# A change to a kernel

A Trainium2 kernel in raw Bass. Each change is traced through the code before it is run; then its result is given, and at the end why.

## The inputs

From the reference program:

~~~python
kernel_name = 'mk_cond_resid_d4_seqx_r4_7ab9fc'
~~~

The reference program's inputs, by name, type and shape:

~~~text
x: float32 [4, 512, 512]
cond_2048: float32 [4, 512]
L0_cond_W_ih: float32 [512, 1536]
L0_cond_W_hh: float32 [512, 1536]
L0_cond_b_ih: float32 [1536]
L0_cond_b_hh: float32 [1536]
L1_cond_coupling: float32 [512, 512]
L1_cond_bias: float32 [512]
L2_cond_rms_weight: float32 [512]
L2_cond_Wk: float32 [512, 512]
L2_cond_Wo: float32 [512, 512]
L2_cond_ln_gamma: float32 [512]
L2_cond_ln_beta: float32 [512]
~~~

## The kernel

This version passes the check below. Parts that the changes do not touch are left out, as marked.

~~~python
import math
import concourse.bass as bass
from concourse import mybir
from contextlib import ExitStack
fp32 = mybir.dt.float32
fp16 = mybir.dt.float16
i32 = mybir.dt.int32
ALU = mybir.AluOpType
ACT = mybir.ActivationFunctionType
AX = mybir.AxisListType
B, T, D = 4, 512, 512
P = 128
K = D // P
KB = K * B
G3 = 3 * K
GC = G3 * B
DT, EPS, ALPHA, BETA, CLAMP = 0.01, 0.08, 0.7, 0.8, 20.0
STEP = [DT / 2, DT / 2, DT, DT / 6]
REST = ALPHA / BETA
LINEAR = [-3.0 * (1 + 1 / STEP[0]), -3.0, -3.0, -3.0 - 6 / DT]
BLOCKS, L2_EPS = 8, 1e-6
BLOCK = T // BLOCKS
def recovery_sums():
    def vec(p=0.0, q1=0.0, q2=0.0, q3=0.0, q4=0.0):
        return [p, q1, q2, q3, q4]
    def lin(*terms):
        return [sum(c * v[i] for c, v in terms) for i in range(5)]
    p1 = vec(p=1)
    q = [vec(q1=1), vec(q2=1), vec(q3=1), vec(q4=1)]
    def slope(qs, ps):
        return lin((EPS, qs), (-EPS * BETA, ps))
# ... lines 32 to 38 left out
    pn = lin((1, p1), (DT / 6, d1), (DT / 3, d2), (DT / 3, d3), (DT / 6, d4))
# ... lines 40 to 43 left out
HALVES = 2
HK, HC = K // HALVES, KB // HALVES
GATE_ORDER = list(range(2 * K, 3 * K)) + list(range(0, 2 * K))
GATES_AFTER = [range(0, K), range(K, 2 * K), range(2 * K, G3), range(0)]
CHUNKS = T // P
GROUPS = CHUNKS * G3
def build(nc, x, cond, W_ih, W_hh, b_ih, b_hh, coupling, fhn_bias, rms_w, Wk, Wo, ln_g, ln_b, out):
    ctx = ExitStack()
    with ctx:
        def sb(name, shape, dt=fp32):
            return ctx.enter_context(nc.sbuf_tensor(name, shape, dt))
        def ps(name, shape, dt=fp32):
            return ctx.enter_context(nc.psum_tensor(name, shape, dt))
        def sem(name):
            return ctx.enter_context(nc.semaphore(name))
        xT_all = sb("xT", [P, T + 1, K, B])
        xT = xT_all[:, 1:T + 1, :, :]
# ... lines 61 to 67 left out
        NS = KB + 2 * G3 + K
# ... lines 69 to 89 left out
        q1plain = sb("q1plain", [P, KB])
# ... lines 91 to 93 left out
        phat = sb("phat", [P, KB])
        x1 = sb("x1", [P, 2, KB])
        uscaled = sb("uscaled", [P, KB])
        uhat = sb("uhat", [P, KB])
        drive0 = sb("drive0", [P, KB])
        pn = sb("pn", [P, KB])
        pterm = sb("pterm", [P, 4, KB])
        sums = sb("sums", [P, 4, KB])
        qterm = sb("qterm", [P, 4, 4, KB])
        scol = sb("scol", [P, KB])
        bhat = sb("bhat", [P, KB])
        clampc = sb("clampc", [P, 2])
        clampq = sb("clampq", [P, 3])
        bank = 512
        psum = ps("psum", [P, 8 * bank])
        def triple(first, stride):
            return psum[:, first:first + 3 * stride].rearrange("p (s c) -> p s c", c=stride)
        half = bank // 2
        def in_halves(ap):
            return ap.rearrange("p (a c) -> p a c", a=HALVES)
        COPIES = 4
        def copies_in(ap):
            return ap.rearrange("p a b -> p (a b)").unsqueeze(1).broadcast_to([P, COPIES, 2 * B])
        def copies_out(first, stride, between):
            return psum[:, first:first + 2 * stride].rearrange("p (s c) -> p s c", c=stride)[
                :, :, 0:COPIES * between].rearrange("p s (r c) -> p r s c", c=between)
# ... lines 120 to 124 left out
        Z_AT, Z_STRIDE = 4 * bank + 112, 400
# ... lines 126 to 145 left out
        def take(at, n):
            return space[:, at * D:(at + n) * D]
# ... lines 148 to 159 left out
        NB = B * BLOCKS
# ... lines 161 to 188 left out
        scales_ready, w_hi = sem("scales_ready"), sem("w_hi")
        whh_ready = sem("whh_ready")
        xT_ready, cpl_ready, tanh0_ready = sem("xT_ready"), sem("cpl_ready"), sem("tanh0_ready")
        h_parts, gibase_ready = sem("h_parts"), sem("gibase_ready")
        nr_mm, z_mm, nr_sum, z_sum = sem("nr_mm"), sem("z_mm"), sem("nr_sum"), sem("z_sum")
        r_ready, z_ready, gated_ready, narg_ready = sem("r_ready"), sem("z_ready"), sem("gated_ready"), sem("narg_ready")
        cand_ready, hdiff_ready, zdiff_ready = sem("cand_ready"), sem("hdiff_ready"), sem("zdiff_ready")
        h_ready, h_hi = sem("h_ready"), sem("h_hi")
        t_parts = [[sem(f"t_parts{s}{a}") for a in "ab"] for s in range(4)]
        stage_mm = [[sem(f"stage_mm{s}{a}") for a in "ab"] for s in range(4)]
        stage_sum = [[sem(f"stage_sum{s}{a}") for a in "ab"] for s in range(4)]
        tanh_ready = [[sem(f"tanh_ready{s}{a}") for a in "ab"] for s in range(4)]
        sq_ready = [sem(f"sq_ready{s}") for s in range(4)]
        qterm_ready = [sem(f"qterm_ready{s}") for s in range(4)]
        pterm_ready, clipped_ready = sem("pterm_ready"), sem("clipped_ready")
        cub_ready = [sem(f"cub_ready{s}") for s in range(4)]
        base_ready = [sem(f"base_ready{s}") for s in range(4)]
        sums_ready = [sem(f"sums_ready{s}") for s in range(4)]
        q1_ready, q1plain_ready, pn_ready = sem("q1_ready"), sem("q1plain_ready"), sem("pn_ready")
        x1_ready, uscaled_ready, uhat_ready = sem("x1_ready"), sem("uscaled_ready"), sem("uhat_ready")
        phat_ready, sums0_ready = sem("phat_ready"), sem("sums0_ready")
        drive0_ready, x2_ready = sem("drive0_ready"), sem("x2_ready")
        out_sem = [sem(f"out_sem{i}") for i in range(2 * K)]
        in_mats, in_rows = sem("in_mats"), sem("in_rows")
# ... lines 213 to 226 left out
        def _(sp):
            def load_x(i):
                sp.dma_start(xrow[:, i % 2, :, :], x[:, i * P:(i + 1) * P, :].rearrange("b p d -> p b d")).then_inc(in_x[i % 2], 16)
# ... lines 230 to 235 left out
            sp.dma_start(c_row, coupling.rearrange("(n p) k -> p n k", p=P)).then_inc(in_c, 16)
            for i in range(2, CHUNKS):
                sp.wait_ge(turned, B * (i - 1))
                load_x(i)
            sp.wait_ge(turned, B * CHUNKS)
            sp.dma_start(grid.rearrange("p b d -> p (b d)"),
                         cond.rearrange("b d -> (b d)").unsqueeze(0).broadcast_to([P, B * D])).then_inc(in_rows, 16)
            for dst, src in ((rms_row, rms_w), (gamma_row, ln_g), (beta_row, ln_b), (query_row, cond[1])):
                sp.dma_start(dst, src.unsqueeze(0).broadcast_to([P, D])).then_inc(in_rows, 16)
            sp.wait_ge(gi_mm, GROUPS)
            sp.dma_start(wk_row, Wk.rearrange("(n p) d -> p n d", p=P)).then_inc(in_mats, 16)
            sp.dma_start(wo_row, Wo.rearrange("(n p) d -> p n d", p=P)).then_inc(in_mats, 16)
            for e in range(B * K):
                sp.wait_ge(final_ready, e + 1)
                sp.dma_start(out[e // K, (e % K) * P:(e % K + 1) * P, :], normed[:, e // K % 2, e % K, :]).then_inc(out_sem[e % (2 * K)], 16)
            for place in range(2 * K):
                sp.wait_ge(out_sem[place], 16 * (B // 2))
        @block.gpsimd
        def _(pool):
            pool.memset(ident[:, :], 0.0).then_inc(ident_raw, 1)
            pool.wait_ge(ident_raw, 1)
            pool.affine_select(out=ident[:, :], in_=ident[:, :], compare_op=ALU.not_equal, fill=1.0, base=0,
                               pattern=[[-1, P]], channel_multiplier=1).then_inc(ident_ready, 1)
            pool.iota(feature[:, :], pattern=[[-P, K]], base=0, channel_multiplier=-1,
                      allow_small_or_imprecise_dtypes=True)
            pool.wait_ge(amax_ready, 3)
            pool.partition_all_reduce(amaxa[:, :], amax[:, :], P, bass.bass_isa.ReduceOp.max).then_inc(amax_all, 1)
            pool.wait_ge(phat_ready, 1)
            def next_drive(v, t_next):
                pool.wait_ge(h_ready, v)
                if t_next >= 2:
                    pool.wait_ge(x2_ready, t_next - 1)
                pool.tensor_tensor(x1[:, t_next % 2, :], xT_all[:, t_next + 1, :, :].rearrange("p k b -> p (k b)"), h[:, :],
                                   ALU.add).then_inc(x1_ready, 1)
                pool.wait_ge(uscaled_ready, v)
                pool.tensor_tensor(uhat[:, :], uscaled[:, :], bhat[:, :], ALU.add).then_inc(uhat_ready, 1)
            def first_drive(v):
                pool.wait_ge(uhat_ready, v)
                pool.wait_ge(phat_ready, v)
                pool.tensor_tensor(drive0[:, :], uhat[:, :], phat[:, :], ALU.subtract).then_inc(drive0_ready, 1)
            def new_x(t):
                pool.wait_ge(q1plain_ready, t + 1)
                pool.tensor_tensor(xT[:, t, :, :].rearrange("p k b -> p (k b)"), x1[:, t % 2, :], q1plain[:, :],
                                   ALU.add).then_inc(x2_ready, 1)
            pool.wait_ge(whh_ready, 1)
            pool.wait_ge(cpl_ready, 1)
            next_drive(1, 0)
            first_drive(1)
            def step(t):
                now, tail = t + 1, t + 2
                pool.wait_ge(pterm_ready, now)
                pool.tensor_tensor(pterm[:, 0:3, :], pterm[:, 0:3, :],
                                   uhat[:, :].unsqueeze(1).broadcast_to([P, 3, KB]), ALU.add).then_inc(sums0_ready, 1)
                pool.wait_ge(qterm_ready[0], now)
                pool.wait_ge(sums0_ready, now)
                pool.tensor_tensor(sums[:, :, :], pterm[:, :, :], qterm[:, 0, :, :], ALU.add).then_inc(sums_ready[0], 1)
                if t >= 1:
                    new_x(t - 1)
                for s in (1, 2):
                    pool.wait_ge(qterm_ready[s], now)
                    pool.wait_ge(sums_ready[s - 1], now)
                    pool.tensor_tensor(sums[:, s:4, :], sums[:, s:4, :], qterm[:, s, s:4, :],
                                       ALU.add).then_inc(sums_ready[s], 1)
                    if s == 1 and tail <= T:
                        next_drive(tail, now)
                if tail <= T:
                    pool.wait_ge(qterm_ready[3], now)
                    pool.wait_ge(sums_ready[2], now)
                    pool.tensor_tensor(pn[:, :], sums[:, 3, :], qterm[:, 3, 3, :], ALU.add).then_inc(pn_ready, 1)
                    pool.wait_ge(pn_ready, now)
                    pool.tensor_scalar(phat[:, :], pn[:, :], clampc[:, 0:1], clampc[:, 1:2],
                                       ALU.min, ALU.max).then_inc(phat_ready, 1)
                    first_drive(tail)
            for t in range(T):
                step(t)
            new_x(T - 1)
            pool.wait_ge(gi_mm, GROUPS)
            pool.memset(onerow[:, :], 1.0)
            pool.memset(pick[:, :, :], 0.0).then_inc(pick_ready, 1)
            pool.wait_ge(pick_ready, 1)
            pool.affine_select(out=pick[:, :, :], in_=pick[:, :, :], compare_op=ALU.not_equal, fill=1.0, base=0,
                               pattern=[[-1, B], [0, P]], channel_multiplier=1).then_inc(pick_ready, 1)
            for b in range(B):
                for n in range(K):
                    e = b * K + n
                    pool.wait_ge(y_ready, e + 1)
                    pool.tensor_tensor(x2s[b % 2][:, n, :], x2s[b % 2][:, n, :], beta_row, ALU.add).then_inc(shifted_ready, 1)
        @block.scalar
        def _(act):
            for src, at, n in ((cond.rearrange("b (k p) -> (b k) p", p=P), 0, KB),
                               (b_ih.rearrange("(n p) -> n p", p=P), KB, G3),
                               (b_hh.rearrange("(n p) -> n p", p=P), KB + G3, G3),
                               (fhn_bias.rearrange("(n p) -> n p", p=P), KB + 2 * G3, K)):
                act.dma_start(small[at:at + n, :], src).then_inc(in_small, 16)
            def turn_x(i):
                for b in range(B):
                    e = i * B + b
                    act.wait_ge(turned, e + 1)
                    act.activation(xT[:, i * P:(i + 1) * P, :, b].rearrange("p t k -> p k t"),
                                   bounce[e % 4].rearrange("p (k t) -> p k t", k=K), ACT.Copy).then_inc(xT_ready, 1)
            def keep_inputs(i, tiles):
                for n in tiles:
                    g = i * G3 + n
                    act.wait_ge(gi_mm, g + 1)
                    act.activation(gi[:, i * P:(i + 1) * P, n, :], gbank[g % 4].rearrange("p (t b) -> p t b", b=B),
                                   ACT.Identity, bias=bias3[:, 2, n:n + 1]).then_inc(gi_ready, 1)
            turn_x(0)
            act.wait_ge(consts_ready, 1)
            for i in range(CHUNKS):
                if i == CHUNKS - 1:
                    act.wait_ge(whh_ready, 1)
                keep_inputs(i, range(0, 2 * K))
                if i + 1 < CHUNKS:
# ... lines 349 to 363 left out
            def gate_input(v, read):
                if read is not None:
                    act.wait_ge(z_sum, read)
                act.activation(rz_base.rearrange("p a (n b) -> p a n b", b=B),
                               gi[:, v - 1, 0:2 * K, :].rearrange("p (a n) b -> p a n b", a=2), ACT.Copy,
                               scale=k_prod).then_inc(gibase_ready, 1)
            def sigmoid_r(v):
                act.wait_ge(nr_sum, v)
                act.activation(rz[:, 0:KB], gates[:, KB:2 * KB], ACT.Sigmoid, scale=k_gate).then_inc(r_ready, 1)
            def sigmoid_z(v):
                act.wait_ge(z_sum, v)
                act.activation(rz[:, KB:2 * KB], gates[:, 2 * KB:3 * KB], ACT.Sigmoid, scale=k_gate).then_inc(z_ready, 1)
            def candidate(v):
                act.wait_ge(narg_ready, v)
                act.activation(cand[:, :], narg[:, :], ACT.Tanh).then_inc(cand_ready, 1)
            def h_high(v, made):
                act.wait_ge(h_ready, made)
                act.activation(hpart[:, :, 0, :], h[:, :].rearrange("p (k b) -> p k b", b=B), ACT.Copy,
                               scale=k_h).then_inc(h_hi, 1)
            for v in (1, 2):
                gate_input(v, v - 1 if v > 1 else None)
                sigmoid_r(v)
                candidate(v)
# ... lines 387 to 392 left out
            def stage_terms(s):
                for r in range(s + 1, 4):
                    ins = act.activation(in_halves(qterm[:, s + 1, r, :]), qt, ACT.Copy, scale=STEP[s] * sums_of[r][s + 2])
                ins.then_inc(qterm_ready[s + 1], 1)
            def first_terms(v):
                act.wait_ge(phat_ready, v)
                for r in range(4):
                    ins = act.activation(pterm[:, r, :], phat[:, :], ACT.Copy, scale=sums_of[r][0])
                ins.then_inc(pterm_ready, 1)
                act.wait_ge(q1_ready, v)
                for r in range(4):
                    ins = act.activation(qterm[:, 0, r, :], q1[:, :], ACT.Copy, scale=STEP[3] * sums_of[r][1])
                ins.then_inc(qterm_ready[0], 1)
            def scaled_drive(v):
                act.wait_ge(x1_ready, v)
                act.activation(uscaled[:, :], x1[:, (v - 1) % 2, :], ACT.Copy, scale=k_c).then_inc(uscaled_ready, 1)
            first_terms(1)
            scaled_drive(1)
            def step(t):
                now, tail, gru = t + 1, t + 2, t + 3
                for s in range(4):
                    for a in range(HALVES):
                        act.wait_ge(stage_sum[s][a], now)
                        arg = qt[:, a, :] if s < 3 else qnext[:, a * HC:(a + 1) * HC]
                        act.activation(tpart[:, (s + 1) % 2, a * HK:(a + 1) * HK, 0, :], arg.rearrange("p (k b) -> p k b", b=B),
                                       ACT.Tanh, scale=k_stage[s])
                        act.activation(tfull[:, a * HC:(a + 1) * HC], arg, ACT.Tanh,
                                       scale=k_stage[s]).then_inc(tanh_ready[s][a], 1)
                    if s < 2:
                        act.activation(in_halves(sq[:, s + 1, :]), qt, ACT.Square,
                                       scale=k_stage[s]).then_inc(sq_ready[s + 1], 1)
                        stage_terms(s)
                    if s == 2:
                        stage_terms(s)
                        act.activation(in_halves(sq[:, s + 1, :]), qt, ACT.Square,
                                       scale=k_stage[s]).then_inc(sq_ready[s + 1], 1)
                    if s == 3:
                        if gru < T:
                            h_high(gru + 1, gru)
                        if tail <= T:
                            first_terms(tail)
                        act.wait_ge(q1_ready, tail)
                        if t >= 1:
                            act.wait_ge(x2_ready, t)
                        act.activation(q1plain[:, :], q1[:, :], ACT.Copy, scale=k_sixth).then_inc(q1plain_ready, 1)
                    if s == 1 and gru <= T:
                        gate_input(gru, tail)
                        sigmoid_r(gru)
                    if s == 1 and tail <= T:
                        scaled_drive(tail)
                    if s == 2 and gru <= T:
                        candidate(gru)
                        sigmoid_z(gru)
            for t in range(T):
                step(t)
            for k in range(2 * K):
                act.wait_ge(mats_turned, k + 1)
                act.activation(wkT[:, k, :] if k < K else woT[:, k - K, :], bounce[k % 4], ACT.Copy).then_inc(mats_ready, 1)
            def row_out(b, n):
                e = b * K + n
                act.wait_ge(x2_turned, e + 1)
                if b >= 2:
                    act.wait_ge(x3_ready, e - 2 * K + 1)
                act.activation(x2s[b % 2][:, n, :], bounce[e % 2], ACT.Copy).then_inc(x2s_ready, 1)
# ... lines 457 to 459 left out
            def distances(b):
                for k in range(K):
                    act.activation(spread[:, b, k, :], grid[:, b, :], ACT.Abs, bias=feature[:, k:k + 1]).then_inc(dist_ready, 1)
# ... lines 463 to 474 left out
            def deviation(b):
                act.wait_ge(var_ready, b + 2)
                act.activation(root[:, :], newton[:, 0, :], ACT.Sqrt).then_inc(root_ready, 1)
            def normalize(b, n):
                e = b * K + n
                act.wait_ge(rstd_ready, b + 1)
                if b >= 2:
                    act.wait_ge(out_sem[e % (2 * K)], 16)
                act.activation(normed[:, b % 2, n, :], ytile[:, n, :], ACT.Identity, bias=shift[:, b % 2, n:n + 1],
                               scale=rstd[:, b % 2, n:n + 1]).then_inc(normed_ready, 1)
# ... lines 485 to 488 left out
            for b in range(B):
                for n in range(K):
# ... lines 491 to 494 left out
                    act.activation(x3T[:, e % 2, :, :].rearrange("p k t -> p (k t)"), bounce[2 + e % 2], ACT.Copy).then_inc(x3T_ready, 1)
                    if b == 0 and n == 1:
                        deviation(1)
                        normalize(1, 0)
                        normalize(1, 1)
                    elif b + 1 < B and (b > 0 or n > 1):
                        normalize(b + 1, n)
                    if b + 2 < B:
# ... lines 503 to 507 left out
        def _(dve):
            done = [0]
            def link(ins):
                done[0] += 1
                ins.then_inc(linked, 1)
                dve.wait_ge(linked, done[0])
# ... lines 514 to 519 left out
            dve.tensor_tensor(bias3[:, 2, 0:2 * K], bias3[:, 0, 0:2 * K], bias3[:, 1, 0:2 * K],
                              ALU.add).then_inc(consts_ready, 1)
            dve.tensor_reduce(amax[:, 2:3], condT[:, :, :].rearrange("p k b -> p (k b)"), AX.X, ALU.max,
                              apply_absolute_value=True).then_inc(amax_ready, 1)
            dve.wait_ge(in_whh, 16)
            dve.tensor_reduce(amax[:, 0:1], w_row, AX.XY, ALU.max, apply_absolute_value=True).then_inc(amax_ready, 1)
            dve.wait_ge(in_c, 16)
            dve.tensor_reduce(amax[:, 1:2], c_row, AX.XY, ALU.max, apply_absolute_value=True).then_inc(amax_ready, 1)
            dve.wait_ge(amax_all, 1)
            link(dve.tensor_scalar(amaxa[:, 2:3], amaxa[:, 2:3], 1.0, None, ALU.max))
            def powers(lo, hi):
                link(dve.tensor_scalar(amaxa[:, lo:hi], amaxa[:, lo:hi], 2.0 ** -24, None, ALU.max))
                link(dve.tensor_scalar(pow2[:, lo:hi].bitcast(i32), amaxa[:, lo:hi].bitcast(i32), 0x7F800000, None, ALU.bitwise_and))
                link(dve.reciprocal(scale[:, lo:hi], pow2[:, lo:hi]))
                dve.tensor_scalar(scale[:, lo:hi], scale[:, lo:hi], 2.0 ** 14, None, ALU.mult).then_inc(scales_ready, 1)
# ... lines 535 to 543 left out
            for n, bound in enumerate((CLAMP, -CLAMP)):
                link(dve.tensor_scalar(clampc[:, n:n + 1], s_c, bound - REST, None, ALU.mult))
            for n, c in enumerate((CLAMP / STEP[3], -CLAMP / STEP[3], 1 / STEP[3])):
                link(dve.tensor_scalar(clampq[:, n:n + 1], s_c, c, None, ALU.mult))
            link(dve.tensor_scalar(fbias[:, :], fbias[:, :], REST, None, ALU.subtract))
            link(dve.memset(scol[:, :], 1.0))
            link(dve.tensor_scalar(scol[:, :], scol[:, :], s_c, None, ALU.mult))
            link(dve.tensor_tensor(bhat[:, :].rearrange("p (k b) -> p k b", b=B),
                                   scol[:, :].rearrange("p (k b) -> p k b", b=B),
                                   fbias[:, :].unsqueeze(2).broadcast_to([P, K, B]), ALU.mult))
            link(dve.tensor_scalar(bias3[:, 3, :], bias3[:, 1, :], kap[:, 1:2], None, ALU.mult))
            cT = condT[:, :, :].rearrange("p k b -> p (k b)")
            dve.tensor_scalar(q1[:, :], cT, clampq[:, 2:3], None, ALU.mult).then_inc(q1_ready, 1)
            link(dve.tensor_copy(h[:, :], cT))
            dve.tensor_scalar(phat[:, :], cT, REST, s_c, ALU.subtract, ALU.mult).then_inc(phat_ready, 1)
            for k in range(K):
                dve.wait_ge(w_hi, k + 1)
                ins = dve.scalar_tensor_tensor(whh[:, 1, k, :], w_row[:, k, :], s_w, whh[:, 0, k, :],
                                               ALU.mult, ALU.subtract)
            ins.then_inc(whh_ready, 1)
            for k in range(K):
                dve.wait_ge(cturned, k + 1)
                link(dve.tensor_scalar(cpl[:, 0, k, :], bounce[k], s_c, None, ALU.mult))
                ins = dve.scalar_tensor_tensor(cpl[:, 1, k, :], bounce[k], s_c, cpl[:, 0, k, :],
                                               ALU.mult, ALU.subtract)
            ins.then_inc(cpl_ready, 1)
            dve.wait_ge(gi_ready, GROUPS)
            dve.tensor_copy(hn_base.rearrange("p (k b) -> p k b", b=B),
                            bias3[:, 3, 2 * K:3 * K].unsqueeze(2).broadcast_to([P, K, B])).then_inc(hn_base_ready, 1)
            dve.wait_ge(hn_base_ready, 1)
            h3 = h[:, :].rearrange("p (k b) -> p k b", b=B)
            def h_high(v):
                dve.tensor_scalar(hpart[:, :, 0, :], h3, s_h, None, ALU.mult).then_inc(h_hi, 1)
            def h_low(v):
                dve.wait_ge(h_hi, v)
                dve.scalar_tensor_tensor(hpart[:, :, 1, :], h3, s_h, hpart[:, :, 0, :],
                                         ALU.mult, ALU.subtract).then_inc(h_parts, 1)
            def sum_nr(v):
                dve.wait_ge(gibase_ready, v)
                dve.wait_ge(nr_mm, v)
                dve.tensor_reduce(gates[:, 0:2 * KB], gate3[0].rearrange("p s c -> p c s")[:, 0:2 * KB, :],
                                  AX.X, ALU.add).then_inc(nr_sum, 1)
            def sum_z(v):
                dve.wait_ge(z_mm, v)
                dve.tensor_reduce(gates[:, 2 * KB:3 * KB], gate3[1].rearrange("p s c -> p c s")[:, 0:KB, :],
                                  AX.X, ALU.add).then_inc(z_sum, 1)
            def reset(v):
                dve.wait_ge(r_ready, v)
                dve.tensor_tensor(gated[:, :], gates[:, 0:KB], rz[:, 0:KB], ALU.mult).then_inc(gated_ready, 1)
            def argument(v):
                dve.wait_ge(gated_ready, v)
                dve.scalar_tensor_tensor(narg[:, :].rearrange("p (k b) -> p k b", b=B),
                                         gated[:, :].rearrange("p (k b) -> p k b", b=B), kap[:, 0:1],
                                         gi[:, v - 1, 2 * K:3 * K, :],
                                         ALU.mult, ALU.add).then_inc(narg_ready, 1)
            def difference(v):
                dve.wait_ge(cand_ready, v)
                dve.tensor_tensor(hdiff[:, :], h[:, :], cand[:, :], ALU.subtract).then_inc(hdiff_ready, 1)
            def weigh(v):
                dve.wait_ge(hdiff_ready, v)
                dve.wait_ge(z_ready, v)
                dve.tensor_tensor(zdiff[:, :], rz[:, KB:2 * KB], hdiff[:, :], ALU.mult).then_inc(zdiff_ready, 1)
            def new_h(v, read=None):
                if read is not None:
                    dve.wait_ge(x1_ready, read)
                dve.wait_ge(zdiff_ready, v)
                dve.tensor_tensor(h[:, :], zdiff[:, :], cand[:, :], ALU.add).then_inc(h_ready, 1)
            dve.wait_ge(in_rows, 80)
            for c1, c2, o1, o2 in ((1.0, 0.5, ALU.add, ALU.mult), (D - 1.0, 0.0, ALU.mult, ALU.max), (D - 1.0, None, ALU.min, None)):
                ins = (dve.tensor_scalar(grid, grid, c1, c2, o1, o2) if o2 else dve.tensor_scalar(grid, grid, c1, None, o1))
                link(ins)
            for v in (1, 2):
                h_high(v)
                h_low(v)
                sum_nr(v)
                reset(v)
                argument(v)
                difference(v)
                sum_z(v)
                weigh(v)
                new_h(v, v - 1 if v > 1 else None)
                dve.wait_ge(h_ready, v)
            h_high(3)
            h_low(3)
            def split_tanh(s, a, v, ready, n):
                dve.wait_ge(ready, n)
                dve.scalar_tensor_tensor(tpart[:, s % 2, a * HK:(a + 1) * HK, 1, :],
                                         tfull[:, a * HC:(a + 1) * HC].rearrange("p (k b) -> p k b", b=B), 1.0,
                                         tpart[:, s % 2, a * HK:(a + 1) * HK, 0, :], ALU.mult, ALU.subtract).then_inc(t_parts[s][a], 1)
            for a in range(HALVES):
                split_tanh(0, a, 1, tanh0_ready, a + 1)
            def square(v):
                dve.wait_ge(q1_ready, v)
                dve.wait_ge(clipped_ready, v)
                dve.scalar_tensor_tensor(square0, q1[:, :], kap[:, 5:6], clipped,
                                         ALU.mult, ALU.mult).then_inc(sq_ready[0], 1)
            def cubic(s, v):
                if s == 0:
                    dve.wait_ge(sq_ready[0], v)
                    dve.scalar_tensor_tensor(cub, square0, LINEAR[0], q1[:, :],
                                             ALU.add, ALU.mult).then_inc(cub_ready[0], 1)
                else:
                    dve.wait_ge(sq_ready[s], v)
                    dve.wait_ge(qterm_ready[s], v)
                    dve.scalar_tensor_tensor(in_halves(cub), in_halves(sq[:, s, :]), LINEAR[s], qt,
                                             ALU.add, ALU.mult).then_inc(cub_ready[s], 1)
            def base(s, v):
                dve.wait_ge(cub_ready[s], v)
                if s == 0:
                    dve.wait_ge(drive0_ready, v)
                    dve.scalar_tensor_tensor(stage_base, in_halves(cub), -STEP[3] / 3, in_halves(drive0[:, :]),
                                             ALU.mult, ALU.add).then_inc(base_ready[0], 1)
                else:
                    dve.wait_ge(sums_ready[s - 1], v)
                    dve.scalar_tensor_tensor(stage_base, in_halves(cub), -STEP[s - 1] / 3, in_halves(sums[:, s - 1, :]),
                                             ALU.mult, ALU.add).then_inc(base_ready[s], 1)
            def sum_stage(s, a, v):
                dve.wait_ge(base_ready[s], v)
                dve.wait_ge(stage_mm[s][a], v)
                dve.tensor_reduce(qt[:, a, :] if s < 3 else qnext[:, a * HC:(a + 1) * HC],
                                  stage3[a].rearrange("p s c -> p c s")[:, 0:HC, :],
                                  AX.X, ALU.add).then_inc(stage_sum[s][a], 1)
            def clip(v):
                dve.wait_ge(stage_sum[3][1], v)
                if v < T:
                    dve.scalar_tensor_tensor(clipped, qnext[:, :], clampq[:, 0:1], lowest,
                                             ALU.min, ALU.max).then_inc(clipped_ready, 1)
                if v > 1:
                    dve.wait_ge(q1plain_ready, v - 1)
                dve.wait_ge(qterm_ready[0], v)
                dve.scalar_tensor_tensor(q1[:, :], qnext[:, :], clampq[:, 0:1], lowest,
                                         ALU.min, ALU.max).then_inc(q1_ready, 1)
            link(dve.memset(lowest, 1.0))
            link(dve.tensor_scalar(lowest, lowest, clampq[:, 1:2], None, ALU.mult))
            dve.tensor_copy(clipped, q1[:, :]).then_inc(clipped_ready, 1)
            square(1)
            cubic(0, 1)
            base(0, 1)
            def step(t):
                now, tail, gru = t + 1, t + 2, t + 3
                gated_step = gru <= T
                sum_stage(0, 0, now)
                sum_stage(0, 1, now)
                split_tanh(1, 0, now, tanh_ready[0][0], now)
                split_tanh(1, 1, now, tanh_ready[0][1], now)
                cubic(1, now)
                base(1, now)
                sum_stage(1, 0, now)
                sum_stage(1, 1, now)
                split_tanh(2, 0, now, tanh_ready[1][0], now)
                split_tanh(2, 1, now, tanh_ready[1][1], now)
                cubic(2, now)
                base(2, now)
                if gated_step:
                    sum_nr(gru)
                sum_stage(2, 0, now)
                sum_stage(2, 1, now)
                if gated_step:
                    reset(gru)
                split_tanh(3, 0, now, tanh_ready[2][0], now)
                if gated_step:
                    argument(gru)
                split_tanh(3, 1, now, tanh_ready[2][1], now)
                cubic(3, now)
                if gated_step:
                    difference(gru)
                    sum_z(gru)
                base(3, now)
                sum_stage(3, 0, now)
                if gated_step:
                    weigh(gru)
                sum_stage(3, 1, now)
                if gated_step:
                    new_h(gru)
                if tail <= T:
                    split_tanh(0, 0, tail, tanh_ready[3][0], now)
                clip(now)
                if tail <= T:
                    split_tanh(0, 1, tail, tanh_ready[3][1], now)
                    square(tail)
                    if gru < T:
                        h_low(gru + 1)
                    cubic(0, tail)
                    base(0, tail)
            for t in range(T):
                step(t)
            dve.wait_ge(x2_ready, T)
            for n in range(BLOCKS):
                dve.tensor_reduce(blk[:, :, :, n], xT[:, n * BLOCK:(n + 1) * BLOCK, :, :].rearrange("p t k b -> p k b t"),
                                  AX.X, ALU.add).then_inc(blk_ready, 1)
            then = link
            def rsqrt(rows_n, cols, var_done, root_sem, v, out_ap):
                dve.wait_ge(root_sem, v)
                a, r, w = newton[0:rows_n, 0, 0:cols], newton[0:rows_n, 1, 0:cols], newton[0:rows_n, 2, 0:cols]
                then(dve.reciprocal(r, root[0:rows_n, 0:cols]))
                then(dve.tensor_tensor(w, r, r, ALU.mult))
                then(dve.tensor_tensor(w, w, a, ALU.mult))
                then(dve.tensor_scalar(w, w, -0.5, 1.5, ALU.mult, ALU.add))
                then(dve.tensor_tensor(out_ap, r, w, ALU.mult))
            then(dve.tensor_tensor(keyq[0:NB, :], rms_row[0:NB, :], query_row[0:NB, :], ALU.mult))
            dve.wait_ge(sumsq_ready, 1)
            then(dve.tensor_tensor(scratch[0:NB, :], pwork[0][0:NB, :], keyq[0:NB, :], ALU.mult))
            then(dve.tensor_reduce(dot[:, :], scratch[0:NB, :], AX.X, ALU.add))
            dve.tensor_scalar(newton[0:NB, 0, 0:1], sumsq[:, :], 1.0 / D, L2_EPS, ALU.mult, ALU.add).then_inc(var_ready, 1)
            rsqrt(NB, 1, None, root_ready, 1, newton[0:NB, 1, 1:2])
            dve.tensor_tensor(score[:, :], dot[:, :], newton[0:NB, 1, 1:2], ALU.mult).then_inc(score_ready, 1)
            dve.wait_ge(srow_mm, 1)
            then(dve.tensor_copy(srow[:, 0, :, :].rearrange("p b n -> p (b n)"), pscore[0:1, 0:NB]))
            then(dve.tensor_reduce(smax[:, 0, :], srow[:, 0, :, :], AX.X, ALU.max))
            dve.tensor_tensor(srow[:, 1, :, :], srow[:, 0, :, :], smax[:, 0, :].unsqueeze(2).broadcast_to([1, B, BLOCKS]),
                              ALU.subtract).then_inc(sexp_in, 1)
            dve.wait_ge(sexp_ready, 1)
            then(dve.tensor_reduce(smax[:, 1, :], srow[:, 2, :, :], AX.X, ALU.add))
            then(dve.reciprocal(smax[:, 2, :], smax[:, 1, :]))
            dve.tensor_tensor(srow[:, 3, :, :], srow[:, 2, :, :], smax[:, 2, :].unsqueeze(2).broadcast_to([1, B, BLOCKS]),
                              ALU.mult).then_inc(attn_ready, 1)
            dve.wait_ge(attn_mm, 1)
            then(dve.tensor_tensor(weighted[:, :, :, :].rearrange("p k b n -> p k (b n)"),
                                   blk[:, :, :, :].rearrange("p k b n -> p k (b n)"),
                                   pwork[1][:, 0:NB].unsqueeze(1).broadcast_to([P, K, NB]), ALU.mult))
            dve.tensor_reduce(att[:, :, :], weighted[:, :, :, :], AX.X, ALU.add).then_inc(att_ready, 1)
            def turn_to_weights(b):
                for k in range(K):
                    e = b * K + k
                    dve.wait_ge(dist_ready, e + 1)
                    dve.tensor_scalar(spread[:, b, k, :], spread[:, b, k, :], 1.0, 1.0, ALU.min, ALU.subtract).then_inc(spread_ready, 1)
            def moments_of(b, tiles):
                dve.wait_ge(projb_ready, b + 1)
                for n in tiles:
                    e = b * K + n
                    dve.wait_ge(x2s_ready, e + 1)
                    if b >= 1:
                        dve.wait_ge(normed_ready, e - K + 1)
                    dve.tensor_tensor(ytile[:, n, :], x2s[b % 2][:, n, :], projb[:, b, :], ALU.add).then_inc(y_ready, 1)
                for n in tiles:
                    dve.wait_ge(y_ready, b * K + n + 1)
# ... lines 780 to 784 left out
            def scale_of(b):
                dve.tensor_scalar(newton[:, 0, :], moments[:, b % 2, :, 1], L2_EPS, None, ALU.add).then_inc(var_ready, 1)
                rsqrt(P, K, None, root_ready, b + 2, rstd[:, b % 2, :])
                dve.scalar_tensor_tensor(shift[:, b % 2, :], moments[:, b % 2, :, 0], -1.0, rstd[:, b % 2, :],
                                         ALU.mult, ALU.mult).then_inc(rstd_ready, 1)
                dve.wait_ge(rstd_ready, b + 1)
            def add_x2(b, n):
                e = b * K + n
                dve.wait_ge(normed_ready, e + 1)
                dve.tensor_tensor(x3[:, b % 2, n, :], normed[:, b % 2, n, :], gamma_row, ALU.mult).then_inc(scaled_ready, 1)
                dve.wait_ge(shifted_ready, e + 1)
                dve.wait_ge(scaled_ready, e + 1)
                dve.tensor_tensor(x3[:, b % 2, n, :], x3[:, b % 2, n, :], x2s[b % 2][:, n, :], ALU.add).then_inc(x3_ready, 1)
            turn_to_weights(0)
            dve.wait_ge(mats_ready, 2 * K)
# ... lines 800 to 807 left out
            for b in range(B):
                for n in range(K):
# ... lines 810 to 816 left out
                    dve.tensor_tensor(normed[:, b % 2, n, :], x3[:, b % 2, n, :], pwork[e % 2][:, :],
                                      ALU.subtract).then_inc(final_ready, 1)
                if b + 2 < B:
                    scale_of(b + 2)
                    turn_to_weights(b + 2)
        @block.tensor
        def _(pe):
            pe.wait_ge(ident_ready, 1)
            def turn_x(i):
                pe.wait_ge(in_x[i % 2], 16 * (i // 2 + 1))
                for b in range(B):
                    e = i * B + b
                    if e >= 4:
                        pe.wait_ge(xT_ready, e - 3)
                    for k in range(K):
                        mm = pe.transpose(bounce[e % 4][:, k * P:(k + 1) * P], xrow[:, i % 2, b, k * P:(k + 1) * P],
                                          ident[:, :])
                    mm.then_inc(turned, 1)
            def input_products(i, tiles):
                for n in tiles:
                    g = i * G3 + n
                    if i == 0 and n % K == 0:
                        pe.wait_ge(in_wih[n // K], 16)
                    if n == 0:
# ... lines 841 to 843 left out
                    for k in range(K):
                        mm = pe.matmul(gbank[g % 4], wih[:, k, n * P:(n + 1) * P], xT[:, i * P:(i + 1) * P, k, :],
                                       start=(k == 0), stop=(k == K - 1))
                    mm.then_inc(gi_mm, 1)
# ... lines 848 to 851 left out
            for i in range(CHUNKS):
                input_products(i, range(0, 2 * K))
                if i == 1:
                    pe.wait_ge(in_c, 16)
                    pe.wait_ge(xT_ready, 2 * B)
                    for k in range(K):
                        for n in range(K):
                            mm = pe.transpose(bounce[k][:, n * P:(n + 1) * P], c_row[:, n, k * P:(k + 1) * P], ident[:, :])
                        mm.then_inc(cturned, 1)
                    pe.wait_ge(cpl_ready, 1)
                if i + 1 < CHUNKS:
                    turn_x(i + 1)
                input_products(i, range(2 * K, G3))
            def gates_mm(c):
                n = GATE_ORDER[c]
                part, col, last = (0, c * B, 2 * K - 1) if c < 2 * K else (1, (c - 2 * K) * B, G3 - 1)
                for k in range(K):
                    for w in range(2):
                        mm = pe.matmul(gate_out[part][:, :, :, col:col + B], whh[:, w, k, n * P:(n + 1) * P],
                                       copies_in(hpart[:, k, :, :]), start=(col == 0 and k == 0 and w == 0),
                                       stop=(c == last and k == K - 1 and w == 1), skip_group_check=True)
                if c == 2 * K - 1:
                    mm.then_inc(nr_mm, 1)
                if c == G3 - 1:
                    mm.then_inc(z_mm, 1)
            pe.wait_ge(whh_ready, 1)
            for v in (1, 2):
                pe.wait_ge(h_parts, v)
                for c in range(G3):
                    gates_mm(c)
            def stage_products(s, ks, ns):
                for n in ns:
                    a, col = n // HK, n % HK * B
                    for k in ks:
                        for w in range(2):
                            mm = pe.matmul(stage_out[a][:, :, :, col:col + B], cpl[:, w, k, n * P:(n + 1) * P],
                                           copies_in(tpart[:, s % 2, k, :, :]), start=(col == 0 and k == 0 and w == 0),
                                           stop=(n % HK == HK - 1 and k == K - 1 and w == 1), skip_group_check=True)
                return mm
            k_first, k_second = range(HK), range(HK, K)
            def step(now, gru):
                for s in range(4):
                    pe.wait_ge(t_parts[s][0], now)
                    stage_products(s, k_first, range(HK + 1))
                    pe.wait_ge(t_parts[s][1], now)
                    stage_products(s, k_second, range(HK)).then_inc(stage_mm[s][0], 1)
                    stage_products(s, k_first, range(HK + 1, K))
                    stage_products(s, k_second, range(HK, K)).then_inc(stage_mm[s][1], 1)
                    if gru is not None:
                        if s == 0:
                            pe.wait_ge(h_parts, gru)
                        for c in GATES_AFTER[s]:
                            gates_mm(c)
# ... lines 905 to 920 left out
            def turn_x2(b, n):
                e = b * K + n
                if e < 2:
                    pe.wait_ge(mats_ready, K + 1 + e)
                else:
                    pe.wait_ge(x2s_ready, e - 1)
                if 2 * K <= e < 2 * K + 2:
                    pe.wait_ge(projb_ready, B)
                for k in range(K):
                    mm = pe.transpose(bounce[e % 2][:, k * P:(k + 1) * P], xT[:, n * P:(n + 1) * P, k, b], ident[:, :])
                mm.then_inc(x2_turned, 1)
            pe.wait_ge(x2_ready, T)
            for b in range(2):
                for n in range(K):
# ... lines 935 to 955 left out
            def turn_x3(e):
                b, n = divmod(e, K)
                pe.wait_ge(x3_ready, e + 1)
                if e >= 2:
                    pe.wait_ge(x3T_ready, e - 1)
                for k in range(K):
                    mm = pe.transpose(bounce[2 + e % 2][:, k * P:(k + 1) * P], x3[:, b % 2, n, k * P:(k + 1) * P], ident[:, :])
                mm.then_inc(x3_turned, 1)
# ... lines 964 to 980 left out
_INS = ['x', 'cond_2048', 'L0_cond_W_ih', 'L0_cond_W_hh', 'L0_cond_b_ih', 'L0_cond_b_hh', 'L1_cond_coupling',
        'L1_cond_bias', 'L2_cond_rms_weight', 'L2_cond_Wk', 'L2_cond_Wo', 'L2_cond_ln_gamma', 'L2_cond_ln_beta']
_OUTS = [((B, T, D), 'float32')]
def kernel(**inputs):
# ... lines 985 to 990 left out
    for name in _INS:
        a = _np.ascontiguousarray(inputs[name])
        arrays[f"in_{name}_dram"] = a
        args.append(nc.dram_tensor(f"in_{name}_dram", a.shape, _mybir.dt.from_np(a.dtype), kind="ExternalInput").ap())
    for i, (shape, dtype) in enumerate(_OUTS):
        dt = _mybir.dt.from_np(_np.dtype(dtype))
        args.append(nc.dram_tensor(f"out_{i}_dram", shape, dt, kind="ExternalOutput").ap())
# ... lines 998 to 1002 left out
~~~

## The check

Each version is built for the chip and then run in the instruction-level simulator with its race detector on. The run must end, and the outputs must be finite and agree with the reference within bounds. A version can fail by a data race, a semaphore race, a deadlock, NaN or inf, wrong values, a read of memory that it has not written, or a refusal by the build. The simulator fills memory that was never written with NaN and refuses most reads of bytes that still belong to an earlier tile.

## Change 1, to the kernel above

~~~diff
--- before.py
+++ after.py
@@ -260,55 +260,6 @@
                       allow_small_or_imprecise_dtypes=True)
             pool.wait_ge(amax_ready, 3)
             pool.partition_all_reduce(amaxa[:, :], amax[:, :], P, bass.bass_isa.ReduceOp.max).then_inc(amax_all, 1)
-            pool.wait_ge(phat_ready, 1)
-            def next_drive(v, t_next):
-                pool.wait_ge(h_ready, v)
-                if t_next >= 2:
-                    pool.wait_ge(x2_ready, t_next - 1)
-                pool.tensor_tensor(x1[:, t_next % 2, :], xT_all[:, t_next + 1, :, :].rearrange("p k b -> p (k b)"), h[:, :],
-                                   ALU.add).then_inc(x1_ready, 1)
-                pool.wait_ge(uscaled_ready, v)
-                pool.tensor_tensor(uhat[:, :], uscaled[:, :], bhat[:, :], ALU.add).then_inc(uhat_ready, 1)
-            def first_drive(v):
-                pool.wait_ge(uhat_ready, v)
-                pool.wait_ge(phat_ready, v)
-                pool.tensor_tensor(drive0[:, :], uhat[:, :], phat[:, :], ALU.subtract).then_inc(drive0_ready, 1)
-            def new_x(t):
-                pool.wait_ge(q1plain_ready, t + 1)
-                pool.tensor_tensor(xT[:, t, :, :].rearrange("p k b -> p (k b)"), x1[:, t % 2, :], q1plain[:, :],
-                                   ALU.add).then_inc(x2_ready, 1)
-            pool.wait_ge(whh_ready, 1)
-            pool.wait_ge(cpl_ready, 1)
-            next_drive(1, 0)
-            first_drive(1)
-            def step(t):
-                now, tail = t + 1, t + 2
-                pool.wait_ge(pterm_ready, now)
-                pool.tensor_tensor(pterm[:, 0:3, :], pterm[:, 0:3, :],
-                                   uhat[:, :].unsqueeze(1).broadcast_to([P, 3, KB]), ALU.add).then_inc(sums0_ready, 1)
-                pool.wait_ge(qterm_ready[0], now)
-                pool.wait_ge(sums0_ready, now)
-                pool.tensor_tensor(sums[:, :, :], pterm[:, :, :], qterm[:, 0, :, :], ALU.add).then_inc(sums_ready[0], 1)
-                if t >= 1:
-                    new_x(t - 1)
-                for s in (1, 2):
-                    pool.wait_ge(qterm_ready[s], now)
-                    pool.wait_ge(sums_ready[s - 1], now)
-                    pool.tensor_tensor(sums[:, s:4, :], sums[:, s:4, :], qterm[:, s, s:4, :],
-                                       ALU.add).then_inc(sums_ready[s], 1)
-                    if s == 1 and tail <= T:
-                        next_drive(tail, now)
-                if tail <= T:
-                    pool.wait_ge(qterm_ready[3], now)
-                    pool.wait_ge(sums_ready[2], now)
-                    pool.tensor_tensor(pn[:, :], sums[:, 3, :], qterm[:, 3, 3, :], ALU.add).then_inc(pn_ready, 1)
-                    pool.wait_ge(pn_ready, now)
-                    pool.tensor_scalar(phat[:, :], pn[:, :], clampc[:, 0:1], clampc[:, 1:2],
-                                       ALU.min, ALU.max).then_inc(phat_ready, 1)
-                    first_drive(tail)
-            for t in range(T):
-                step(t)
-            new_x(T - 1)
             pool.wait_ge(gi_mm, GROUPS)
             pool.memset(onerow[:, :], 1.0)
             pool.memset(pick[:, :, :], 0.0).then_inc(pick_ready, 1)
@@ -676,6 +627,47 @@
             link(dve.memset(lowest, 1.0))
             link(dve.tensor_scalar(lowest, lowest, clampq[:, 1:2], None, ALU.mult))
             dve.tensor_copy(clipped, q1[:, :]).then_inc(clipped_ready, 1)
+            def drive_sum(v):
+                dve.wait_ge(h_ready, v)
+                if v >= 3:
+                    dve.wait_ge(x2_ready, v - 2)
+                dve.tensor_tensor(x1[:, (v - 1) % 2, :], xT[:, v - 1, :, :].rearrange("p k b -> p (k b)"), h[:, :],
+                                  ALU.add).then_inc(x1_ready, 1)
+            def drive_scaled(v):
+                dve.wait_ge(uscaled_ready, v)
+                dve.tensor_tensor(uhat[:, :], uscaled[:, :], bhat[:, :], ALU.add).then_inc(uhat_ready, 1)
+            def first_drive(v):
+                dve.wait_ge(uhat_ready, v)
+                dve.wait_ge(phat_ready, v)
+                dve.tensor_tensor(drive0[:, :], uhat[:, :], phat[:, :], ALU.subtract).then_inc(drive0_ready, 1)
+            def new_x(t):
+                dve.wait_ge(q1plain_ready, t + 1)
+                dve.tensor_tensor(xT[:, t, :, :].rearrange("p k b -> p (k b)"), x1[:, t % 2, :], q1plain[:, :],
+                                  ALU.add).then_inc(x2_ready, 1)
+            def first_sums(v):
+                dve.wait_ge(pterm_ready, v)
+                dve.tensor_tensor(pterm[:, 0:3, :], pterm[:, 0:3, :],
+                                  uhat[:, :].unsqueeze(1).broadcast_to([P, 3, KB]), ALU.add).then_inc(sums0_ready, 1)
+            def add_terms(s, v):
+                dve.wait_ge(qterm_ready[s], v)
+                if s == 0:
+                    dve.wait_ge(sums0_ready, v)
+                    dve.tensor_tensor(sums[:, :, :], pterm[:, :, :], qterm[:, 0, :, :], ALU.add).then_inc(sums_ready[0], 1)
+                else:
+                    dve.wait_ge(sums_ready[s - 1], v)
+                    dve.tensor_tensor(sums[:, s:4, :], sums[:, s:4, :], qterm[:, s, s:4, :],
+                                      ALU.add).then_inc(sums_ready[s], 1)
+            def add_last(v):
+                dve.wait_ge(qterm_ready[3], v)
+                dve.wait_ge(sums_ready[2], v)
+                dve.tensor_tensor(pn[:, :], sums[:, 3, :], qterm[:, 3, 3, :], ALU.add).then_inc(pn_ready, 1)
+            def clip_p(v):
+                dve.wait_ge(pn_ready, v - 1)
+                dve.tensor_scalar(phat[:, :], pn[:, :], clampc[:, 0:1], clampc[:, 1:2],
+                                  ALU.min, ALU.max).then_inc(phat_ready, 1)
+            drive_sum(1)
+            drive_scaled(1)
+            first_drive(1)
             square(1)
             cubic(0, 1)
             base(0, 1)
@@ -687,15 +679,24 @@
                 split_tanh(1, 0, now, tanh_ready[0][0], now)
                 split_tanh(1, 1, now, tanh_ready[0][1], now)
                 cubic(1, now)
+                first_sums(now)
+                if t >= 1:
+                    new_x(t - 1)
+                add_terms(0, now)
                 base(1, now)
+                if tail <= T:
+                    drive_sum(tail)
                 sum_stage(1, 0, now)
                 sum_stage(1, 1, now)
                 split_tanh(2, 0, now, tanh_ready[1][0], now)
                 split_tanh(2, 1, now, tanh_ready[1][1], now)
                 cubic(2, now)
+                add_terms(1, now)
                 base(2, now)
                 if gated_step:
                     sum_nr(gru)
+                if tail <= T:
+                    drive_scaled(tail)
                 sum_stage(2, 0, now)
                 sum_stage(2, 1, now)
                 if gated_step:
@@ -705,13 +706,19 @@
                     argument(gru)
                 split_tanh(3, 1, now, tanh_ready[2][1], now)
                 cubic(3, now)
+                add_terms(2, now)
                 if gated_step:
                     difference(gru)
+                base(3, now)
+                if gated_step:
                     sum_z(gru)
-                base(3, now)
+                if tail <= T:
+                    add_last(now)
                 sum_stage(3, 0, now)
                 if gated_step:
                     weigh(gru)
+                if tail <= T:
+                    clip_p(tail)
                 sum_stage(3, 1, now)
                 if gated_step:
                     new_h(gru)
@@ -719,6 +726,7 @@
                     split_tanh(0, 0, tail, tanh_ready[3][0], now)
                 clip(now)
                 if tail <= T:
+                    first_drive(tail)
                     split_tanh(0, 1, tail, tanh_ready[3][1], now)
                     square(tail)
                     if gru < T:
@@ -727,6 +735,7 @@
                     base(0, tail)
             for t in range(T):
                 step(t)
+            new_x(T - 1)
             dve.wait_ge(x2_ready, T)
             for n in range(BLOCKS):
                 dve.tensor_reduce(blk[:, :, :, n], xT[:, n * BLOCK:(n + 1) * BLOCK, :, :].rearrange("p t k b -> p k b t"),
~~~

### Trace

1. The hunks, in order.
 - Hunk 1 (gpsimd): deletes the `phat_ready`, `whh_ready` and `cpl_ready` waits, `next_drive`, `first_drive`, `new_x`, `step`, the T loop and `new_x(T - 1)`. Buffers: x1, uhat, drive0, xT, pterm, sums, pn, phat. Semaphores: x1_ready, uhat_ready, drive0_ready, x2_ready, sums0_ready, sums_ready, pn_ready, phat_ready.
 - Hunk 2 (vector, after the `clipped` copy): defines the same work as `drive_sum` to `clip_p`, and calls `drive_sum(1)`, `drive_scaled(1)`, `first_drive(1)`.
 - Hunk 3 (vector step): adds first_sums, new_x, add_terms(0), drive_sum(tail), add_terms(1), drive_scaled(tail).
 - Hunk 4: adds add_terms(2), add_last, clip_p; puts `base(3, now)` ahead of `sum_z(gru)`.
 - Hunk 5: adds `first_drive(tail)` after `clip(now)`.
 - Hunk 6: adds `new_x(T - 1)` after the loop.

2. Operands and indices. Every moved operation is `tensor_tensor` or `tensor_scalar` on SBUF tensors, which VectorE can read and write. `xT_all[:, t_next + 1]` with t_next = v - 1 is `xT_all[:, v]`; `xT = xT_all[:, 1:T + 1]`, so `xT[:, v - 1]` names the same bytes. No buffer grows. The slot `x1[:, (v - 1) % 2]` matches `x1[:, t_next % 2]`. This part agrees.

3. Counts. `phat_ready` is 1 from the vector prologue, and `clip_p(tail)` in step t raises it to t + 2 = tail, which `first_terms(tail)` waits for. `clip_p(2)` waits for `pn_ready` 1, given by `add_last(1)`. `x2_ready` rises to t in `new_x(t - 1)`, ahead of `drive_sum(t + 2)`, which waits for t. At the end `new_x(T - 1)` makes T. `x1_ready` is raised by `drive_sum(1)` and by `drive_sum(tail)` for tail 2 to 512, in total 512, as before.

4. Order inside a step, read as an in-order vector stream against scalar, middle trip t = 100 (now 101, tail 102, gru 103).
 - `first_sums(101)` needs `pterm_ready` 101, from scalar's `first_terms(101)` at the end of step 99. That needs `phat_ready` 101 and `q1_ready` 101, both given in vector step 99.
 - `new_x(99)` needs `q1plain_ready` 100, which scalar gives at the end of step 99. Scalar's wait there is `x2_ready` 99, given by `new_x(98)` in vector step 99.
 - `drive_sum(102)` needs `h_ready` 102, from `new_h(102)` in step 99.
 - `drive_scaled(102)` needs `uscaled_ready` 102. Scalar reaches `scaled_drive` after `sigmoid_r(103)`, which needs `nr_sum` 103; vector has issued `sum_nr(103)` just before.
 - `weigh(103)` needs `z_ready`, after `z_sum` 103, which is issued before it although `base(3)` now precedes `sum_z`.
 The steady loop has no cycle.

5. Last trip, t = 511: tail = 513 > T, so no drive_sum, drive_scaled, add_last, clip_p or first_drive. `add_terms(1)` and `add_terms(2)` still run. `new_x(510)` is followed by `new_x(511)` after the loop, on `q1plain_ready` 512. That closes.

6. Does same-engine reuse have waits? The Trainium skill's VectorE page says the DRAIN does not make a same-engine read-after-write safe. In the moved chain `first_drive` waits for `uhat_ready`, `add_terms(0)` for `sums0_ready`, later add_terms for the previous `sums_ready`, `clip_p` for `pn_ready`. `drive_sum` waits for `x2_ready` and `h_ready`. The reads carry a semaphore each.

7. The write of h over the value that `drive_sum` reads: `new_h(gru)` in step t follows `drive_sum(tail)`. `x1_ready` tail leads to scalar's `scaled_drive(tail)`, then to `drive_scaled(tail)`'s wait on `uscaled_ready`, which vector passes before `new_h(gru)`. Ordered.

8. The first trips remain: who uses the semaphores of the deleted gpsimd block before the new vector calls? `drive_sum(1)` stands after `dve.tensor_copy(clipped, q1[:, :])`, which itself stands after the prologue loop `for v in (1, 2):`. In that loop the untouched line is `new_h(v, v - 1 if v > 1 else None)`. For v = 1, read is None: no wait on x1. For v = 2, read = 1, and the body issues `dve.wait_ge(x1_ready, read)`, a wait for x1_ready ≥ 1.

9. Who can raise `x1_ready` to 1? Before the change, gpsimd's `next_drive(1, 0)`, which waited only for `h_ready` 1, whh and cpl and so ran beside the vector prologue. That call is deleted. The remaining printed increment is in `drive_sum`, on the vector stream, and its first call lies after the prologue loop. Could an unprinted line raise it? The old counts give 512 increments for `scaled_drive(1..T)` from gpsimd alone, and no printed line of another engine raises it. An extra one would let scalar read x1 early. Nothing printed supports such a line.

10. The stall by hand. Vector finishes v = 1: `h_ready` = 1. For v = 2, h_high(2), h_low(2), sum_nr(2), reset, argument, difference, sum_z(2) and weigh(2) proceed. PE supplies nr_mm and z_mm 2; scalar's prologue loop supplies gate_input(2), sigmoid_r and candidate on printed waits. Then vector waits at x1_ready ≥ 1 with the value 0. Its queue never reaches `drive_sum(1)`. Scalar comes to `scaled_drive(1)`, waiting for `x1_ready` 1; PE waits for later `h_parts` or `t_parts`; sync waits for `final_ready`. The vector engine waits for an increment that only its own later instruction makes.

11. A second matter behind that one: `drive_sum(1)` is placed after both prologue values of h, so h would hold version 2, while the first drive needs version 1. `dve.wait_ge(h_ready, 1)` is met by either. This would give wrong values, but it lies behind the wait of step 10 and is never reached.

12. The gpsimd tail now runs early: after `gi_mm` GROUPS it memsets `onerow` and `pick` while the recurrence may still run. Their placement is in left-out lines, so an overlap cannot be decided here. It does not release `x1_ready` either.

13. Weighing: the cycle of step 10 is met on every schedule, in the prologue, before any new vector instruction executes. The wrong first drive of step 11 cannot be reached and the early memsets of step 12 are undecided. The forecast is a hang at `dve.wait_ge(x1_ready, read)` for v = 2.

Verdict before the run: it deadlocks (chance of passing: 3 in 100).

### Result

The version deadlocked.

~~~text
DeadlockException: Deadlock detected!
simulate(): machine quiescent with 64 timeline(s) still parked — deadlock:
  core 0 I-130: parked on SemWait { wait: SyncWait { sync_type: semaphore, id: 238, ant_name: Some("y_ready"), wait_mode: sem_ge_imm, wait_value: Some(1), wait_reg: None }, receive_overhead_ns: 35 }
  core 0 I-30322: parked on SemWait { wait: SyncWait { sync_type: semaphore, id: 198, ant_name: Some("x1_ready"), wait_mode: sem_ge_imm, wait_value: Some(1), wait_reg: None }, receive_overhead_ns: 11 }
  core 0 I-340: parked on SemWait { wait: SyncWait { sync_type: semaphore, id: 198, ant_name: Some("x1_ready"), wait_mode: sem_ge_imm, wait_value: Some(1), wait_reg: None }, receive_overhead_ns: 8 }
[cut]
~~~

## Trying a fix

Step 10: the two `x1_ready` ≥ 1 waits in the cut message, I-30322 and I-340, match `new_h(2, 1)` and `scaled_drive(1)`; I-130 is gpsimd's `y_ready` wait. Step 11 fixes the place: the increment must come between `new_h(1)` and `new_h(2)`.

~~~diff
--- before.py
+++ after.py
@@ -560,4 +560,10 @@
                 dve.wait_ge(zdiff_ready, v)
                 dve.tensor_tensor(h[:, :], zdiff[:, :], cand[:, :], ALU.add).then_inc(h_ready, 1)
+            def drive_sum(v):
+                dve.wait_ge(h_ready, v)
+                if v >= 3:
+                    dve.wait_ge(x2_ready, v - 2)
+                dve.tensor_tensor(x1[:, (v - 1) % 2, :], xT[:, v - 1, :, :].rearrange("p k b -> p (k b)"), h[:, :],
+                                  ALU.add).then_inc(x1_ready, 1)
             dve.wait_ge(in_rows, 80)
             for c1, c2, o1, o2 in ((1.0, 0.5, ALU.add, ALU.mult), (D - 1.0, 0.0, ALU.mult, ALU.max), (D - 1.0, None, ALU.min, None)):
@@ -575,4 +581,6 @@
                 new_h(v, v - 1 if v > 1 else None)
                 dve.wait_ge(h_ready, v)
+                if v == 1:
+                    drive_sum(1)
             h_high(3)
             h_low(3)
@@ -628,10 +636,4 @@
             link(dve.tensor_scalar(lowest, lowest, clampq[:, 1:2], None, ALU.mult))
             dve.tensor_copy(clipped, q1[:, :]).then_inc(clipped_ready, 1)
-            def drive_sum(v):
-                dve.wait_ge(h_ready, v)
-                if v >= 3:
-                    dve.wait_ge(x2_ready, v - 2)
-                dve.tensor_tensor(x1[:, (v - 1) % 2, :], xT[:, v - 1, :, :].rearrange("p k b -> p (k b)"), h[:, :],
-                                  ALU.add).then_inc(x1_ready, 1)
             def drive_scaled(v):
                 dve.wait_ge(uscaled_ready, v)
@@ -666,5 +668,4 @@
                 dve.tensor_scalar(phat[:, :], pn[:, :], clampc[:, 0:1], clampc[:, 1:2],
                                   ALU.min, ALU.max).then_inc(phat_ready, 1)
-            drive_sum(1)
             drive_scaled(1)
             first_drive(1)
~~~

`drive_sum(1)` now reads version 1 of h and raises `x1_ready` to 1 before `new_h(2, 1)` waits for it, so that write also stays behind the read. The call is moved, not doubled, so the total remains 512. `drive_sum(2)` in step 0 still reads version 2. The remaining risk is the early gpsimd writes of `onerow` and `pick`, whose placement is left out; their wait for `gi_mm` probably suffices. Chance of passing: 85 in 100.

The patched version passed the check.

The run confirms that the prologue no longer stalls and that the early order of `onerow` and `pick`, whose placement is left out, raised no complaint; the patched version was not run on a chip. The patch cures the fault: one call moves ahead of the wait and no wait is dropped. It gives up no part of the move to vector, and the printed lines show no second place to mend.

## Why change 1 failed

A queue that takes its instructions in order cannot be released by an increment that it issues later itself. The Trainium skill's PSUM page states that the VectorE queue is strict FIFO; the order of the calls comes from the code. Before the change, `next_drive(1, 0)` on gpsimd's separate queue made the increment of `x1_ready` that `new_h(2, 1)` waits for. A chip would hang too: the skill's hang page lists an unsatisfiable set of semaphore waits as a cause. Not run.

The trace in hindsight. One clause of step 9 is false, that `next_drive(1, 0)` waited only for `h_ready` 1, whh and cpl: gpsimd's queue also waited ahead of it for `amax_ready` 3 and `phat_ready` 1, whose increments vector issues before the prologue loop, so the forecast does not turn on it. Steps 8 to 10 decided it, and their wait and count of 512 hold.

Step 11's second fault was real in the code, since the late call would have read h after `new_h(2)`. The patched version lacks it, because `drive_sum(1)` now runs at v = 1. The loop that step 4 judged free of cycles is unchanged in the patched version, which ran to the end. Step 12's doubt over `onerow` and `pick` rested on left-out lines; the patch leaves that early order alone, and the check accepted it, in the simulator only. Step 10's account of where PE parks also touches left-out lines.

To carry over. When work moves from one engine's queue to another's, list every wait in the receiving queue that depends, directly or through another engine, on the semaphores that the moved work raises, untouched prologue calls included. Check that the moved increments which each such wait needs are issued ahead of that wait; later increments may come after it.
